# A change to a kernel

A Trainium2 kernel in raw Bass. Each change is traced through the code before it is run; then its result is given, and at the end why.

## The inputs

From the reference program:

~~~python
kernel_name = 'mk_flamingo_gated_d1_seqx_r2_3d3e7c'
~~~

The reference program's inputs, by name, type and shape:

~~~text
x: float32 [8, 224, 1024]
ctx_2048: float32 [8, 750, 1024]
g_xattn: float32 [1]
g_ffn: float32 [1]
L0_xattn_Wq: float32 [1024, 1024]
L0_xattn_Wk: float32 [1024, 1024]
L0_xattn_Wv: float32 [1024, 1024]
L0_ffn_w1: float32 [2816, 1024]
L0_ffn_w2: float32 [2816, 1024]
L0_ffn_w3: float32 [1024, 2816]
~~~

## The kernel

This version passes the check below. Parts that the changes do not touch are left out, as marked.

~~~python
from contextlib import ExitStack
import concourse.bass as bass
from concourse import mybir
ALU = mybir.AluOpType
ACT = mybir.ActivationFunctionType
AX_X = mybir.AxisListType.X
F32 = mybir.dt.float32
F32R = mybir.dt.float32r
F16 = mybir.dt.float16
BF16 = mybir.dt.bfloat16
P = 128
B, S, D = 8, 224, 1024
SK = 750
NH, DH = 32, 32
F = 2816
KC = D // P
TOK = B * S
NT = TOK // P
KT, KW = 6, 125
G, HG = 4, 8
GC = HG * DH
# ... lines 22 to 31 stand in the diff
CH = ((0, 512), (512, 512), (1024, 512), (1536, 256))
MP = 2 * P
NM = TOK // MP
WPAIRS = 3 * FJ // 2
LN_EPS, RMS_EPS, Q_EPS = 1e-5, 1e-6, 1e-8
SCALE = float(DH) ** -0.5
ROOT = float(DH) ** 0.5
LN128 = 4.852030263919617
def wait(eng, sem, n):
# ... lines 41 to 47 stand in the diff
    hid_d = nc.dram_tensor("hidden", [P, FJ, 2, TOK], F16, kind="Internal").ap()
    top = ExitStack()
    def sem(name):
        return top.enter_context(nc.semaphore(name))
    def sb(scope, name, shape, dt):
        return scope.enter_context(nc.sbuf_tensor(name, shape, dt))
    with top:
        ident = sb(top, "ident", [P, P], F32)
        identh = sb(top, "identh", [P, P], F16)
        ones = sb(top, "ones", [P, P], F32)
        mhalf = sb(top, "mhalf", [P, 16], F32)
        mone = sb(top, "mone", [P, HG], F32)
# ... lines 60 to 66 left out
        oraw = sb(top, "oraw", [P, 2, 2, HG, VW], F32)
        osum = sb(top, "osum", [P, HG, DH], F32)
        oinv = sb(top, "oinv", [P, HG], F32)
        oatt = sb(top, "oatt", [P, 2, 2, HG, DH], F32)
# ... lines 71 to 74 left out
        ps = top.enter_context(nc.psum_tensor("ps", [P, 8, 512], F32))
        def bank(b, dt=F32):
            v = ps[:, b, :]
            return v if dt == F32 else v.bitcast(dt)
# ... lines 79 to 82 left out
        pa = ExitStack()
        wqraw = sb(pa, "wqraw", [P, 4, D], F32)
        wqhi = sb(pa, "wqhi", [P, KC, D], F32R)
        wqlo = sb(pa, "wqlo", [P, KC, D], F32R)
        xraw = sb(pa, "xraw", [P, 2, D], F32)
        xn = sb(pa, "xn", [P, D], F32)
        xhi = sb(pa, "xhi", [P, 2, D], F32R)
# ... lines 90 to 97 stand in the diff
        xrs = sb(pa, "xrs", [P, 2, 1], F32)
        qss = sb(pa, "qss", [P, 16], F32)
        qms = sb(pa, "qms", [P, 16], F32)
        qrs = sb(pa, "qrs", [P, 16], F32)
        pa.close()
        pb = ExitStack()
        craw = sb(pb, "craw", [P, 3, KC, KW], F32)
        chi = sb(pb, "chi", [P, 2, KC, KW], F32R)
        clo = sb(pb, "clo", [P, 2, KC, KW], F32R)
        kst = sb(pb, "kst", [P, 2, HG, SK], F16)
        val = sb(pb, "val", [P, 2, KT, HG, VW], BF16)
        qT = sb(pb, "qT", [P, 2, HG, S], F16)
        pf = sb(pb, "pf", [P, 6, 2 * S], F32)
        phi = sb(pb, "phi", [P, 6, 2, S], F16)
# ... lines 112 to 122 stand in the diff
        def ln_slot_memory(scope, n):
            return (sb(scope, f"cx{n}", [LT, D], F32), sb(scope, f"ca{n}", [LT, D], F32),
                    sb(scope, f"cn{n}", [LT, 2, D], F16))
        ln_mem = {2: ln_slot_memory(top, 2), 3: ln_slot_memory(top, 3)}
        early = ExitStack()
        ln_mem[1] = ln_slot_memory(early, 1)
# ... lines 129 to 132 left out
        xnTh = sb(pc, "xnTh", [P, KC, TOK], F16)
        xnTl = sb(pc, "xnTl", [P, KC, TOK], F16)
        stage = sb(pc, "stage", [LT, 4, 2, D], F16)
# ... lines 136 to 140 left out
        hh = sb(pc, "hh", [P, 2, 2, 512], F16)
        pc.close()
        pd = ExitStack()
        hid1 = sb(pd, "hid1", [P, FJ, 2, MP], F16)
        x1b = sb(pd, "x1b", [P, 2, D], F32)
        sb(pd, "unused", [P, 2 * KC * TOK * 2 // 4 - FJ * MP - 2 * D], F32)
        hid = (sb(pd, "hid0", [P, FJ, 2, MP], F16), hid1)
# ... lines 148 to 156 left out
        xhi_ready = sem("xhi_ready"); xlo_ready = sem("xlo_ready")
        q_ready = sem("q_ready"); qsq_ready = sem("qsq_ready"); qss_ready = sem("qss_ready")
        qms_ready = sem("qms_ready"); qrs_ready = sem("qrs_ready"); qhat_ready = sem("qhat_ready")
        qhi_ready = sem("qhi_ready"); qlo_ready = sem("qlo_ready"); qT_ready = sem("qT_ready")
        qTa_ready = sem("qTa_ready"); qTb_ready = sem("qTb_ready")
        q_saved = [sem(f"q_saved{i}") for i in range(2)]
# ... lines 163 to 173 stand in the diff
        plo_ready = sem("plo_ready"); pv_done = sem("pv_done"); o_ready = sem("o_ready")
        pool_step = sem("pool_step"); att_ready = sem("att_ready")
        att_saved = [sem(f"att_saved{i}") for i in range(2)]
        gsum_ready = sem("gsum_ready"); gmat_ready = sem("gmat_ready")
        gall_ready = sem("gall_ready"); thr_step = sem("thr_step")
        lx_in = [sem(f"lx_in{i}") for i in range(4)]
# ... lines 180 to 197 left out
        def units(eng, unit, group=None):
            for u in range(U):
                if group and u % B == 0:
                    group(u // B)
                unit(u, u % 2, min(u, 2), u % B, u // B, u >= (G - 1) * B + LNLAG)
            unit(U, 0, U, None, None, False)
            unit(U + 1, 1, U + 1, None, None, False)
        def projects(k):
            return k < U
        def attends(k, r, lag):
            return (k >= 2 or (k == 1 and r >= lag)) and k <= U or (k == U + 1 and r < lag)
        def behind(k, t, n):
            if k == 0:
                return t >= n
            return k < U or (k == U and t < n)
        LN_FIRST = {10: 2, 11: 4, 12: 7, 13: 8}
        LN_SLOT = {10: 2, 11: 3, 12: 1, 13: 0, 14: 2, 15: 3}
        def ln_tiles(u, k, t, ln, stage):
            after = {"add": 0, "stats": 1, "norm": 2, "low": 2 if ln else 3}[stage]
            if ln:
                i = 2 * (u - (G - 1) * B - LNLAG)
                return [i + h for h in range(2) if t - 3 * h == after]
            return [i for i, n in LN_FIRST.items() if k >= U and n == (k - U) * KT + t - after]
# ... lines 221 to 229 left out
        def phase_b_over(eng):
            eng.wait_ge(pv_done, NQ * U)
            eng.wait_ge(o_ready, 8 * U)
# ... lines 233 to 235 left out
        def _(sp):
# ... lines 237 to 239 left out
            for kc in range(KC):
                if kc >= 4:
                    sp.wait_ge(wqlo_ready, kc - 3)
                sp.dma_start(wqraw[:, kc % 4, :], wq_d[:, kc, :]).then_inc(wq_in[kc % 4], 16)
            sp.dma_start(wkraw[:, :, :], wkv_d[0, :, :, :]).then_inc(wk_in, 16)
            def save_q(h, i, c):
# ... lines 246 to 253 stand in the diff
                    sp.dma_start(xraw[:, par, :], x_d[i + 2, :, :]).then_inc(x_in[par], 16)
                if not (isinstance(i, int) and i == 0):
                    save_q(2 * i - 2, i - 1, 0)
                    save_q(2 * i - 1, i - 1, 1)
            def load_ctx(T, slot, idx):
                wait(sp, clo_ready, T - 2)
# ... lines 260 to 263 left out
                load_ctx(t, t, t)
            for c in range(2):
                save_q(2 * NT - 2 + c, NT - 1, c)
            for c in range(2):
                sp.wait_ge(q_saved[c], 32 * NT)
# ... lines 269 to 277 stand in the diff
                    sp.dma_start(wraw[:, 1 - s, m, :], wffn_d[m * (FJ // 2) + j, :, s, :]).then_inc(w_in[s], 16)
            def ln_load(i):
                s, b = ln_slot(i), i // 2
                if ln_slot(i) == 0:
                    sp.wait_ge(wklo_ready, KC * G)
                else:
                    sp.wait_ge(kv_ready, KT * U)
                sp.wait_ge(att_saved[b % 2], 32 * (((G - 1) * B + b) // 2 + 1) - (16 if i == NL - 2 else 0))
                wait(sp, ln_saved[s], 32 * ln_uses(i))
                cx, ca, _ = ln_mem[s]
                sp.dma_start(cx[:, :], x_d.rearrange("i p d -> (i p) d")[i * LT:i * LT + LT, :]
                             ).then_inc(lx_in[s], 16)
                for g in range(G):
                    r0 = LT * (i % 2)
                    sp.dma_start(ca[:, GC * g:GC * g + GC], att_d[g * B + b, r0:r0 + LT, :]).then_inc(lx_in[s], 16)
            def ln_save(i):
                s = ln_slot(i)
                _, ca, cn = ln_mem[s]
# ... lines 296 to 311 stand in the diff
                            i = 2 * (b - LNLAG) + t // 4
                            if i:
                                ln_save(i - 1)
                            ln_load(i)
                        if t == 2:
                            if k >= 2:
                                sp.wait_ge(gsum_ready, u * 2 - 2)
# ... lines 319 to 328 stand in the diff
                    save_att(U - 2, 0)
# ... lines 330 to 336 stand in the diff
            def prefetch_w(g):
                sp.wait_ge(wklo_ready, KC * g)
                sp.dma_start(wkraw[:, :, :], wkv_d[g, :, :, :]).then_inc(wk_in, 16)
            for u in range(U):
                g = u // B
                unit_b(u, u % 2, min(u, 2), u % B, g, u >= (G - 1) * B + LNLAG)
                if u == 0 or (u % B == 1 and 0 < g < G - 1):
                    prefetch_w(g + 1)
            unit_b(U, 0, U, None, None, False)
            unit_b(U + 1, 1, U + 1, None, None, False)
# ... lines 347 to 355 left out
            save_att(U - 1, 1, (0,))
# ... lines 357 to 359 left out
            save_att(U - 1, 1, (1,))
# ... lines 361 to 372 left out
            def load_hid(m, par):
                sp.dma_start(hid[par][:, :, :, :], hid_d[:, :, :, bass.ds(m * MP, MP)]).then_inc(hid_in[par], 16)
            def save_hid(j, s, last=False):
                for c, (c0, n) in enumerate(CH):
# ... lines 377 to 382 left out
                    sp.dma_start(hid_d[:, j, :, c0:c0 + n], hh[:, c % 2, :, 0:n]).then_inc(hid_saved[c % 2], 16)
# ... lines 384 to 392 left out
            def load_x1(m, tt):
                sp.dma_start(x1b[:, tt, :], x1_d[bass.ds(m * MP + tt * P, P), :]).then_inc(x1_in[tt], 16)
            def save_out(m, tt):
                sp.wait_ge(ob_ready, m * 2 + tt + 1)
                sp.dma_start(out_d[bass.ds(m * MP + tt * P, P), :], ob[:, tt, :]).then_inc(out_saved[tt], 16)
            load_hid(1, 1)
            for tt in range(2):
                load_x1(0, tt)
            def step_d(m, par, more_x1, more_hid):
# ... lines 402 to 404 left out
                for tt in range(2):
                    save_out(m, tt)
                    if more_x1:
                        load_x1(m + 1, tt)
# ... lines 409 to 414 left out
            for tt in range(2):
                sp.wait_ge(out_saved[tt], 16 * NM)
        @block.gpsimd
        def _(pool):
            pool.memset(ident[:, :], 0.0).then_inc(pool_step, 1)
            pool.memset(identh[:, :], 0.0).then_inc(pool_step, 1)
# ... lines 421 to 424 left out
            pool.memset(rmseps[:, :], DH * RMS_EPS).then_inc(consts_ready, 1)
            pool.wait_ge(pool_step, 2)
            for m in (ident, identh):
# ... lines 428 to 453 left out
            def k_rstd(T):
                pool.wait_ge(kss_ready, T + 1)
                wait(pool, krs_ready, T)
                pool.tensor_tensor(kms[0:KW, :], kss[0:KW, :], rmseps[0:KW, 0:HG], ALU.add
                                   ).then_inc(kms_ready, 1)
                pool.wait_ge(kms_ready, T + 1)
                wait(pool, khat_ready, T)
                pool.tensor_tensor(krs[0:KW, :], kms[0:KW, :], mhalf[0:KW, 0:HG], ALU.pow
# ... lines 462 to 468 stand in the diff
                    pool.wait_ge(o_ready, a * 8 + 8)
                    wait(pool, att_saved[par], (a - par) * 16)
                wait(pool, att_ready, a * 2 + qt)
                pool.tensor_tensor(osum[0:n, :, :], o[:, :, 0:DH], o[:, :, 2 * DH:3 * DH], ALU.add
                                   ).then_inc(o_step, 1)
                pool.wait_ge(o_step, done + 1)
                pool.tensor_tensor(osum[0:n, :, :], osum[0:n, :, :], o[:, :, DH:2 * DH], ALU.add
                                   ).then_inc(o_step, 1)
                pool.tensor_tensor(oinv[0:n, :], o[:, :, 3 * DH], mone[0:n, :], ALU.pow).then_inc(o_step, 1)
                pool.wait_ge(o_step, done + 3)
                pool.tensor_tensor(oinv[0:n, :], oinv[0:n, :], tanhs[0:n, 0:1].to_broadcast([n, HG]), ALU.mult
                                   ).then_inc(o_step, 1)
                pool.wait_ge(o_step, done + 4)
                pool.tensor_tensor(oatt[0:n, par, qt, :, :], osum[0:n, :, :],
                                   oinv[0:n, :].unsqueeze(2).to_broadcast([n, HG, DH]), ALU.mult
                                   ).then_inc(att_ready, 1)
            def ln_add(i):
                s = ln_slot(i)
                cx, ca, _ = ln_mem[s]
# ... lines 488 to 496 left out
            def ln_low(i):
                cx, _, cn = ln_mem[ln_slot(i)]
                pool.wait_ge(cnh_ready, i + 1)
                pool.tensor_tensor(cn[:, 1, :], cx[:, :], cn[:, 0, :], ALU.subtract).then_inc(cnl_ready, 1)
            def unit_b(u, par, k, b, g, ln):
                for t in range(KT):
                    if behind(k, t, 1):
                        k_rstd(u * KT + (t - 1))
# ... lines 505 to 521 left out
        def _(act):
            act.wait_ge(gates_in, 16)
            act.activation(tanhs[:, :], gates[:, :], ACT.Tanh).then_inc(tanh_ready, 1)
            def x_high(i, par):
                act.wait_ge(xT_ready, i + 1)
                wait(act, q_ready, 2 * (i - 1))
                act.activation(xhi[:, par, :], ps[:, 0:2, :].rearrange("p b n -> p (b n)"), ACT.Copy
                               ).then_inc(xhi_ready, 1)
            x_high(0, 0)
            for kc in range(KC):
                act.wait_ge(wq_in[kc % 4], 16 * (kc // 4 + 1))
                act.activation(wqhi[:, kc, :], wqraw[:, kc % 4, :], ACT.Copy).then_inc(wqhi_ready, 1)
            def w_high(g, kcs=range(KC)):
                act.wait_ge(wk_in, g * 16 + 16)
                if g:
                    act.wait_ge(kv_ready, g * (B * KT))
                for kc in kcs:
                    act.activation(wkhi[:, kc, :], wkraw[:, kc, :], ACT.Copy).then_inc(wkhi_ready, 1)
            def half(h, c):
                b = 2 + c
                act.wait_ge(q_ready, h + 1)
                wait(act, qss_ready, h)
                act.activation(qsq[:, :, :], bank(b).rearrange("p (h d) -> p h d", d=DH), ACT.Square
                               ).then_inc(qsq_ready, 1)
# ... lines 546 to 559 stand in the diff
                for c in range(2):
                    h = 2 * i + c
                    half(h, c)
                    if not first:
                        half_out(h - 2, i - 1, c)
                    if c == 0 and (not last or last == NT - 2):
# ... lines 566 to 574 left out
            def ln_high(i):
                cx, _, cn = ln_mem[ln_slot(i)]
                act.wait_ge(cn_ready, i + 1)
                act.activation(cn[:, 0, :], cx[:, :], ACT.Copy).then_inc(cnh_ready, 1)
            def ctx_high(T, par, slot, use):
                act.wait_ge(ctx_in[slot], use)
                wait(act, kv_ready, T - 1)
                act.activation(chi[:, par, :, :], craw[:, slot, :, :], ACT.Copy).then_inc(chi_ready, 1)
# ... lines 583 to 586 left out
            def unit_b(u, par, k, b, g, ln):
                for r in range(NQ):
                    t, j = r // 4, r % 4
                    Tb = u * KT + (t - 1)
                    pt = (par * KT + t - 1) % 2
                    vt = (t - 1) % KT
                    vp = par if t >= 1 else 1 - par
                    def value_high():
                        wait(act, pv_done, (u - 1) * NQ - 2 if t == 1 else (u - 1) * NQ if t > 1
                             else (u - 2) * NQ)
                        act.activation(val[0:KW, vp, vt, :, DH:2 * DH],
                                       bank(pt)[0:KW, GC:2 * GC].rearrange("p (h d) -> p h d", d=DH),
                                       ACT.Copy).then_inc(v1_ready, 1)
                    if j == 0 and behind(k, t, 1):
                        act.wait_ge(kv_ready, Tb + 1)
                        wait(act, kss_ready, Tb)
                        act.activation(ksq[0:KW, :, :],
                                       bank(pt)[0:KW, 0:GC].rearrange("p (h d) -> p h d", d=DH), ACT.Square
# ... lines 605 to 607 left out
                    if j == 1 and projects(k):
                        tn = par * KT + t + 1
                        slot = tn % 3
                        uses = (u - par) * 32 + 16 * (tn // 3 + 1)
                        ctx_high(u * KT + (t + 1), tn % 2, slot, uses)
                    if j == 3 and behind(k, t, 1):
                        act.wait_ge(vres_ready, Tb + 1)
                        act.activation(val[0:KW, vp, vt, :, 2 * DH:3 * DH], vres[0:KW, :, :], ACT.Copy
# ... lines 616 to 634 stand in the diff
                        R = (u - 1) * NQ + e
                        act.wait_ge(p_ready, R + 1)
                        if not (k == 1 and e < 6):
                            act.wait_ge(pv_done, R - 5)
                        act.activation(phi[0:KW, e % 6, :, :],
                                       pf[0:KW, e % 6, :].rearrange("p (t n) -> p t n", t=2), ACT.Copy
                                       ).then_inc(phi_ready, 1)
                    if attends(k, r, SHIFT):
                        e = r - SHIFT
                        R = (u - 1) * NQ + e
                        act.wait_ge(s_ready, R + 1)
                        if not (k == 1 and e < 6):
                            act.wait_ge(plo_ready, R - 5)
                        act.activation(pf[0:KW, e % 6, :], bank(3 + e % 3)[0:KW, 0:2 * S], ACT.Exp,
# ... lines 649 to 656 left out
            def x_out(i):
                act.wait_ge(cnT_ready, i + 1)
                act.activation(xnTh[:, :, i * LT:i * LT + LT],
                               bank(4 + 2 * (i % 2), F16).rearrange("p (k n) -> p k n", n=P)[:, :, 0:LT],
                               ACT.Copy).then_inc(xnTh_ready, 1)
            def hidden(j, first):
                for c, (c0, n) in enumerate(CH):
# ... lines 664 to 671 left out
                    act.activation(sg[:, c % 2, 0:n], bank(c % 2)[:, 0:n], ACT.Sigmoid).then_inc(sg_ready, 1)
# ... lines 673 to 675 left out
                    act.activation(hh[:, c % 2, 0, 0:n], hf[:, c % 2, 0:n], ACT.Copy).then_inc(hh_ready, 1)
# ... lines 677 to 680 left out
        def _(dve):
# ... lines 682 to 689 left out
            def x_norm2(i, par):
                dve.wait_ge(xrs_ready, i + 1)
                wait(dve, xT_ready, i)
                dve.tensor_scalar(xn[:, :], xraw[:, par, :], bag[:, par, 0:1], xrs[:, par, :], ALU.subtract,
                                  ALU.mult).then_inc(xn_ready, 1)
            def x_low(i, par):
                dve.wait_ge(xhi_ready, i + 1)
                dve.tensor_tensor(xlo[:, par, :], ps[:, 0:2, :].rearrange("p b n -> p (b n)"),
                                  xhi[:, par, :].bitcast(F32), ALU.subtract).then_inc(xlo_ready, 1)
# ... lines 699 to 702 left out
            for kc in range(KC):
                dve.wait_ge(wqhi_ready, kc + 1)
                dve.tensor_tensor(wqlo[:, kc, :], wqraw[:, kc % 4, :], wqhi[:, kc, :].bitcast(F32),
                                  ALU.subtract).then_inc(wqlo_ready, 1)
            x_norm2(1, 1)
            def w_low(g, kcs=range(KC)):
                for kc in kcs:
                    dve.wait_ge(wkhi_ready, g * KC + (kc + 1))
                    dve.tensor_tensor(wklo[:, kc, :], wkraw[:, kc, :], wkhi[:, kc, :].bitcast(F32),
                                      ALU.subtract).then_inc(wklo_ready, 1)
# ... lines 713 to 715 left out
                dve.tensor_reduce(qss[:, :], qsq[:, :, :], AX_X, ALU.add).then_inc(qss_ready, 1)
            def half_norm(h, c):
                dve.wait_ge(qrs_ready, h + 1)
                wait(dve, qlo_ready, h)
                dve.scalar_tensor_tensor(out=qhat[:, :, :], in0=bank(2 + c).rearrange("p (h d) -> p h d", d=DH),
                                         scalar=ROOT, in1=qrs[:, :].unsqueeze(2).to_broadcast([P, 16, DH]),
# ... lines 722 to 735 stand in the diff
                for c in range(2):
                    h = 2 * i + c
                    half_sums(h)
                    if not (first and c == 0):
                        half_low(h - 1, 1 - c)
                    if not first:
# ... lines 742 to 757 left out
            dve.memset(val[:, :, :, :, 3 * DH:VW], 1.0).then_inc(v3_ready, 1)
# ... lines 759 to 767 left out
            def ln_norm(i):
                s = ln_slot(i)
                cx, ca, _ = ln_mem[s]
                dve.wait_ge(lrs_ready, i + 1)
                dve.tensor_scalar(cx[:, :], ca[:, :], cag[:, s, 0:1], crs[:, s, :], ALU.subtract, ALU.mult
                                  ).then_inc(cn_ready, 1)
            def ctx_low(T, par, slot):
                dve.wait_ge(chi_ready, T + 1)
                dve.tensor_tensor(clo[:, par, :, :], craw[:, slot, :, :], chi[:, par, :, :].bitcast(F32),
                                  ALU.subtract).then_inc(clo_ready, 1)
# ... lines 778 to 781 left out
            def quantise(j, pair, s, ms=range(3)):
                dve.wait_ge(w_in[s], pair * 48 + 48)
                for m in ms:
# ... lines 785 to 798 left out
                    dve.scalar_tensor_tensor(out=dst, in0=wraw[:, 1 - s, m, :], scalar=thr[:, 1, m:m + 1],
                                             in1=wneg[:, :], op0=ALU.is_gt, op1=ALU.subtract
# ... lines 801 to 805 left out
            def thresholds():
                dve.wait_ge(gall_ready, 1)
                dve.tensor_scalar(thr[:, 0, :], bank(0)[:, 0:3], 1.0 / (F * D), Q_EPS, ALU.mult, ALU.add
# ... lines 809 to 813 left out
            def unit_b(u, par, k, b, g, ln):
                for r in range(NQ):
                    t, j = r // 4, r % 4
                    Tb = u * KT + (t - 1)
                    pt = (par * KT + t - 1) % 2
                    vt = (t - 1) % KT
                    vp = par if t >= 1 else 1 - par
                    if k == U and r == 20:
                        weight_sums()
                    if k == U + 1 and r == 4:
                        thresholds()
                    if k == U + 1 and r == 6:
# ... lines 826 to 834 stand in the diff
                        dve.tensor_reduce(kss[0:KW, :], ksq[0:KW, :, :], AX_X, ALU.add).then_inc(kss_ready, 1)
                    if j == (2 if t == 1 else 1) and behind(k, t, 1):
                        dve.wait_ge(v1_ready, Tb + 1)
                        if k or t > 1:
                            dve.wait_ge(v3_ready, Tb + 1)
                        dve.tensor_tensor(vres[0:KW, :, :],
                                          bank(pt)[0:KW, GC:2 * GC].rearrange("p (h d) -> p h d", d=DH),
                                          val[0:KW, vp, vt, :, DH:2 * DH], ALU.subtract
                                          ).then_inc(vres_ready, 1)
                    if j == 1 and projects(k):
                        tn = par * KT + t + 1
                        ctx_low(u * KT + (t + 1), tn % 2, tn % 3)
                    if j == 2 and behind(k, t, 1):
                        dve.wait_ge(krs_ready, Tb + 1)
                        wait(dve, klo_ready, Tb)
                        dve.scalar_tensor_tensor(
                            out=khat[0:KW, :, :], in0=bank(pt)[0:KW, 0:GC].rearrange("p (h d) -> p h d", d=DH),
                            scalar=ROOT, in1=krs[0:KW, :].unsqueeze(2).to_broadcast([KW, HG, DH]),
                            op0=ALU.mult, op1=ALU.mult).then_inc(khat_ready, 1)
# ... lines 854 to 864 stand in the diff
                                          val[0:KW, vp, vt, :, 2 * DH:3 * DH], ALU.subtract
                                          ).then_inc(v3_ready, 1)
                    if r in (7, 15) and k <= U:
                        a = r // 8
                        if a == 0:
                            dve.wait_ge(gw_in[par], (u - par) * 8 + 16)
                        dve.tensor_reduce(gsum[:, bass.ds(u * 2 + a, 1)], gbuf[:, par, a, :], AX_X, ALU.add,
                                          apply_absolute_value=True).then_inc(gsum_ready, 1)
                    if attends(k, r, SHIFT + 1):
                        e = r - SHIFT - 1
                        dve.wait_ge(phi_ready, (u - 1) * NQ + e + 1)
                        dve.tensor_tensor(plo[0:KW, e % 6, :, :],
                                          pf[0:KW, e % 6, :].rearrange("p (t n) -> p t n", t=2),
                                          phi[0:KW, e % 6, :, :], ALU.subtract).then_inc(plo_ready, 1)
# ... lines 879 to 887 left out
            def x_out(i):
                dve.wait_ge(cnT_ready, i + 1)
                dve.tensor_copy(xnTl[:, :, i * LT:i * LT + LT],
                                bank(5 + 2 * (i % 2), F16).rearrange("p (k n) -> p k n", n=P)[:, :, 0:LT]
                                ).then_inc(xnTl_ready, 1)
            def hidden(j, first):
                for c, (c0, n) in enumerate(CH):
# ... lines 895 to 902 left out
                    dve.tensor_tensor(hf[:, c % 2, 0:n], bank(2 + c % 2)[:, 0:n], sg[:, c % 2, 0:n], ALU.mult
                                      ).then_inc(hf_ready, 1)
                    dve.wait_ge(hh_ready, m + 1)
                    dve.tensor_tensor(hh[:, c % 2, 1, 0:n], hf[:, c % 2, 0:n], hh[:, c % 2, 0, 0:n],
                                      ALU.subtract).then_inc(hl_ready, 1)
# ... lines 908 to 925 left out
            def result(m, par, first):
                for tt in range(2):
                    dve.wait_ge(y_ready, m * 2 + tt + 1)
                    dve.wait_ge(x1_in[tt], m * 16 + 16)
                    if not first:
                        dve.wait_ge(out_saved[tt], m * 16)
                    b0 = 4 * par + 2 * tt
                    dve.scalar_tensor_tensor(out=ob[:, tt, :], in0=ps[:, b0:b0 + 2, :].rearrange("p b n -> p (b n)"),
                                             scalar=tanhs[:, 1:2], in1=x1b[:, tt, :], op0=ALU.mult,
# ... lines 935 to 940 left out
        def _(pe):
            pe.wait_ge(consts_ready, 7)
            def x_transpose(i):
                pe.wait_ge(xn_ready, i + 1)
                wait(pe, xlo_ready, i)
                for kc in range(KC):
                    mm = pe.transpose(ps[:, kc // 4, (kc % 4) * P:(kc % 4) * P + P],
                                      xn[:, kc * P:kc * P + P], ident[:, :])
                mm.then_inc(xT_ready, 1)
            def q_half(h, i, par, c, first):
                pe.wait_ge(xlo_ready, i + 1)
                wait(pe, qhat_ready, h - 1)
                for kc in range(KC):
                    if first:
                        pe.wait_ge(wqlo_ready, kc + 1)
                    cols = slice(512 * c, 512 * c + 512)
                    for n, (a, w) in enumerate(((xhi, wqhi), (xhi, wqlo), (xlo, wqhi))):
                        mm = pe.matmul(bank(2 + c), a[:, par, kc * P:kc * P + P], w[:, kc, cols],
                                       start=(kc == 0 and n == 0), stop=(kc == KC - 1 and n == 2))
                mm.then_inc(q_ready, 1)
            def q_stack(h, c):
# ... lines 962 to 971 stand in the diff
                first = isinstance(i, int) and i == 0
                for c in range(2):
                    q_half(2 * i + c, i, par, c, first and c == 0)
                    if not first:
                        q_stack(2 * i - 2 + c, c)
# ... lines 977 to 983 left out
            def unit_b(u, par, k, b, g, ln):
                for r in range(NQ):
                    t, j = r // 4, r % 4
                    T = u * KT + t
                    pt = (par * KT + t) % 2
                    if k == U + 1 and r == 0:
                        pe.wait_ge(gmat_ready, 1)
                        pe.matmul(bank(0)[:, 0:3], ones[:, :], gmat[:, :], start=True, stop=True
                                  ).then_inc(gall_ready, 1)
                    if projects(k):
                        if j == 0:
                            pe.wait_ge(clo_ready, T + 1)
                            if k >= 1 or t >= 2:
                                wait(pe, khat_ready, T - 1)
                                wait(pe, vres_ready, T - 1)
                        for kc in (2 * j, 2 * j + 1):
                            if t == 0 and par == 0 and (k == 0 or not (isinstance(g, int) and g == 0)) and not ln:
                                pe.wait_ge(wklo_ready, g * KC + (kc + 1))
                            for n, (a, w) in enumerate(((chi, wkhi), (chi, wklo), (clo, wkhi))):
                                mm = pe.matmul(bank(pt)[0:KW, :], a[:, pt, kc, :], w[:, kc, :],
                                               start=(kc == 0 and n == 0), stop=(kc == KC - 1 and n == 2))
                        if j == 3:
                            mm.then_inc(kv_ready, 1)
                    if attends(k, r, SHIFT):
                        e = r - SHIFT
# ... lines 1009 to 1018 stand in the diff
                            kt = 2 * c + n
                            mm = pe.matmul(bank(3 + e % 3)[0:KW, S * n:S * n + S],
                                           kst[:, ap, hd, KW * kt:KW * kt + KW], qT[:, ap, hd, :],
                                           start=True, stop=True)
                        mm.then_inc(s_ready, 1)
                    if attends(k, r, SHIFT + LAG):
                        e = r - SHIFT - LAG
                        ap = 1 - par if e >= 0 else par
                        hd, c = (e % NQ) // 3, e % 3
                        R = (u - 1) * NQ + e
                        sl = e % 6
                        pair = hd // 2
                        if e == 0:
                            pe.wait_ge(v3_ready, u * KT + 1)
# ... lines 1033 to 1058 stand in the diff
            phase_b_over(pe)
            def xn_transpose(i):
                pe.wait_ge(stage_in[i % 4], 16 * (i // 4 + 1))
                wait(pe, xnTh_ready, i - 1)
                wait(pe, xnTl_ready, i - 1)
                for part in range(2):
                    for kc in range(KC):
                        mm = pe.transpose(bank(4 + 2 * (i % 2) + part, F16)[:, kc * P:kc * P + LT],
                                          stage[:, i % 4, part, kc * P:kc * P + P], identh[0:LT, 0:LT])
                mm.then_inc(cnT_ready, 1)
            for i in X_TRANSPOSED[0]:
                xn_transpose(i)
            def hidden(j, s, first):
# ... lines 1072 to 1074 left out
                for c, (c0, n) in enumerate(CH):
                    if first:
                        pe.wait_ge(xnTh_ready, -(-(c0 + n) // LT))
                        pe.wait_ge(xnTl_ready, -(-(c0 + n) // LT))
                    if not (first and c < 2):
                        pe.wait_ge(hf_ready, j * 4 + c - 1)
                    for m in range(2):
                        o = bank(2 * m + c % 2)[:, 0:n]
                        for kc in range(KC):
                            for part, xt in enumerate((xnTh, xnTl)):
                                mm = pe.matmul(o, w12q[:, s, m, kc, :], xt[:, kc, c0:c0 + n],
                                               start=(kc == 0 and part == 0), stop=(kc == KC - 1 and part == 1))
# ... lines 1087 to 1089 left out
                    mm.then_inc(h_ready, 1)
# ... lines 1091 to 1100 left out
            def result(m, par, first):
                pe.wait_ge(hid_in[par], (m - par) * 8 + 16)
                for tt in range(2):
                    if not first:
                        pe.wait_ge(ob_ready, m * 2 + tt - 3)
                    for c in range(2):
                        for j in range(FJ):
                            for part in range(2):
                                mm = pe.matmul(bank(4 * par + 2 * tt + c),
                                               hid[par][:, j, part, P * tt:P * tt + P],
                                               w3q[:, j, 512 * c:512 * c + 512],
                                               start=(j == 0 and part == 0), stop=(j == FJ - 1 and part == 1))
                    mm.then_inc(y_ready, 1)
# ... lines 1114 to 1119 left out
def kernel(x, ctx_2048, g_xattn, g_ffn, L0_xattn_Wq, L0_xattn_Wk, L0_xattn_Wv, L0_ffn_w1, L0_ffn_w2, L0_ffn_w3):
# ... lines 1121 to 1126 left out
    wkv = wkv.reshape(G, GC, 2, KC, P).transpose(0, 4, 3, 2, 1).reshape(G, P, KC, 512)
    w12 = [np.asarray(w).reshape(FJ, P, KC, P).transpose(0, 3, 2, 1).reshape(FJ, P, D)
           for w in (L0_ffn_w1, L0_ffn_w2)]
    w3 = np.asarray(L0_ffn_w3).T.reshape(FJ, P, D)
    wffn = np.stack([*w12, w3]).reshape(WPAIRS, 2, P, D).transpose(0, 2, 1, 3)
    arrays = {
        "in_x": c(np.asarray(x).reshape(NT, P, D)),
        "in_ctx": c(np.asarray(ctx_2048).reshape(B * KT, KW, KC, P).transpose(0, 3, 2, 1)),
# ... lines 1135 to 1140 left out
    args = [nc.dram_tensor(n, a.shape, F32, kind="ExternalInput").ap() for n, a in arrays.items()]
    out = nc.dram_tensor("out", (TOK, D), F32, kind="ExternalOutput").ap()
    flamingo_kernel(nc, *args, out)
    r = run_bass_kernel_spmd(nc, [arrays], core_ids=[0])
    return r.results[0]["out"].reshape(B, S, D)
~~~

## The check

Each version is built for the chip and then run in the instruction-level simulator with its race detector on. The run must end, and the outputs must be finite and agree with the reference within bounds. A version can fail by a data race, a semaphore race, a deadlock, NaN or inf, wrong values, a read of memory that it has not written, or a refusal by the build. The simulator fills memory that was never written with NaN and refuses most reads of bytes that still belong to an earlier tile.

## Change 1, to the kernel above

~~~diff
--- before.py
+++ after.py
@@ -22,10 +22,14 @@
 U = G * B
 NQ = 4 * KT
 VW = 3 * DH + 1
-SHIFT = 5
+SHIFT = 7
 LAG = 3
+OLAG = SHIFT + LAG + 6
+NP = HG // 2
+HD2 = 2 * DH
 LNLAG = 3
-QROWS = (P, S - P)
+QCOLS = (slice(0, P), slice(S - P, S))
+QSAVED = ((0, P), (2 * P - S, P))
 LT = 112
 NL = TOK // LT
 FJ = F // P
@@ -41,7 +45,7 @@
     if not isinstance(n, int) or n > 0:
         eng.wait_ge(sem, n)
 def flamingo_kernel(nc, x_d, ctx_d, wq_d, wkv_d, wffn_d, gates_d, out_d):
-    qst_d = nc.dram_tensor("q_stacks", [G, P, HG, TOK], F16, kind="Internal").ap()
+    qst_d = nc.dram_tensor("q_pairs", [G, NP, P, TOK], F16, kind="Internal").ap()
     att_d = nc.dram_tensor("attention", [U, S, GC], F32, kind="Internal").ap()
     cn_d = nc.dram_tensor("x1_normalised", [TOK, 2, D], F16, kind="Internal").ap()
     x1_d = nc.dram_tensor("x_after_attention", [TOK, D], F32, kind="Internal").ap()
@@ -90,8 +94,8 @@
         xlo = sb(pa, "xlo", [P, 2, D], F32R)
         qsq = sb(pa, "qsq", [P, 16, DH], F32)
         qhat = sb(pa, "qhat", [P, 16, DH], F32)
-        qnat = sb(pa, "qnat", [P, 2, 16, 4, DH], F16)
-        qTs = sb(pa, "qTs", [P, 2, 16, P], F16)
+        qnat = sb(pa, "qnat", [P, 2, 16, 2, DH], F16)
+        qTs = sb(pa, "qTs", [P, 2, 2 * NP, P], F16)
         bst = sb(pa, "bst", [P, 2, 6], F32)
         bag = sb(pa, "bag", [P, 2, 2], F32)
         vep = sb(pa, "vep", [P, 1], F32)
@@ -112,11 +116,12 @@
         plo = sb(pb, "plo", [P, 6, 2, S], F16)
         ksq = sb(pb, "ksq", [P, HG, DH], F32)
         khat = sb(pb, "khat", [P, HG, DH], F32)
-        knat = sb(pb, "knat", [P, 2, HG, 4, DH], F16)
+        knat = sb(pb, "knat", [P, 2, HG, 2, DH], F16)
         vres = sb(pb, "vres", [P, HG, DH], F32)
         kss = sb(pb, "kss", [P, HG], F32)
         kms = sb(pb, "kms", [P, HG], F32)
         krs = sb(pb, "krs", [P, HG], F32)
+        kpair = sb(pb, "kpair", [P, 2, NP, SK], F16)
         gbuf = sb(pb, "gbuf", [P, 2, 2, D], F32)
         pb.close()
         ab.close()
@@ -163,11 +168,12 @@
         wk_in = sem("wk_in"); wkhi_ready = sem("wkhi_ready"); wklo_ready = sem("wklo_ready")
         ctx_in = [sem(f"ctx_in{i}") for i in range(3)]
         q_in = [sem(f"q_in{i}") for i in range(2)]
+        kst_in = [[sem(f"kst_in{i}_{h}") for h in range(2)] for i in range(2)]
         gw_in = [sem(f"gw_in{i}") for i in range(2)]
         chi_ready = sem("chi_ready"); clo_ready = sem("clo_ready"); kv_ready = sem("kv_ready")
         ksq_ready = sem("ksq_ready"); kss_ready = sem("kss_ready"); kms_ready = sem("kms_ready")
         krs_ready = sem("krs_ready"); khat_ready = sem("khat_ready"); khi_ready = sem("khi_ready")
-        klo_ready = sem("klo_ready"); kT_ready = sem("kT_ready"); kst_ready = sem("kst_ready")
+        klo_ready = sem("klo_ready"); kT_ready = sem("kT_ready"); kpair_ready = sem("kpair_ready")
         v1_ready = sem("v1_ready"); vres_ready = sem("vres_ready"); v2_ready = sem("v2_ready")
         v3_ready = sem("v3_ready")
         s_ready = sem("s_ready"); p_ready = sem("p_ready"); phi_ready = sem("phi_ready")
@@ -246,8 +252,8 @@
                 sp.wait_ge(qTa_ready, h + 1)
                 sp.wait_ge(qTb_ready, h + 1)
                 for g in range(2):
-                    sp.dma_start(qst_d[2 * c + g, :, :, bass.ds(i * P, P)],
-                                 qTs[:, c, HG * g:HG * g + HG, :]).then_inc(q_saved[c], 16)
+                    sp.dma_start(qst_d[2 * c + g, :, :, i * P:i * P + P].rearrange("p r t -> r p t"),
+                                 qTs[:, c, NP * g:NP * g + NP, :]).then_inc(q_saved[c], 16)
             def step_a(i, par, last):
                 if not last:
                     sp.wait_ge(xn_ready, i + 1)
@@ -269,9 +275,10 @@
             def save_att(a, par, qts=(0, 1)):
                 sp.wait_ge(att_ready, 2 * a + 1 + qts[-1])
                 for qt in qts:
-                    n = QROWS[qt]
-                    sp.dma_start(att_d[a, qt * P:qt * P + n, :],
-                                 oatt[0:n, par, qt, :, :].rearrange("p h d -> p (h d)")
+                    r0, r1 = QSAVED[qt]
+                    q0 = QCOLS[qt].start
+                    sp.dma_start(att_d[a, q0 + r0:q0 + r1, :],
+                                 oatt[r0:r1, par, qt, :, :].rearrange("p h d -> p (h d)")
                                  ).then_inc(att_saved[par], 16)
             def load_w(j, s):
                 for m in range(3):
@@ -296,16 +303,34 @@
                 sp.wait_ge(cnl_ready, i + 1)
                 sp.dma_start(x1_d[i * LT:i * LT + LT, :], ca[:, :]).then_inc(ln_saved[s], 16)
                 sp.dma_start(cn_d[i * LT:i * LT + LT, :, :], cn[:, :, :]).then_inc(ln_saved[s], 16)
+            def stack_k(v, part):
+                t0, t1 = ((0, 4), (4, KT))[part]
+                sp.wait_ge(kpair_ready, v * KT + t1)
+                if v >= 2:
+                    sp.wait_ge(s_ready, (v - 1) * NQ)
+                for i in range(2):
+                    for s in range(2):
+                        sp.dma_start(kst[HD2 * i:HD2 * i + HD2, v % 2, s:HG:2, KW * t0:KW * t1],
+                                     kpair[HD2 * s:HD2 * s + HD2, v % 2, :, KW * t0:KW * t1]
+                                     ).then_inc(kst_in[v % 2][part], 16)
             def unit_b(u, par, k, b, g, ln):
                 if projects(k):
                     for t in range(KT):
                         if k or t >= 3:
                             load_ctx(u * KT + t, (par * KT + t) % 3, b * KT + t)
+                        if t == 3 and k >= 1:
+                            stack_k(u - 1, 0)
+                        if t == 4 and k >= 1:
+                            stack_k(u - 1, 1)
                         if t == KT - 1:
                             if k >= 2:
                                 sp.wait_ge(s_ready, (u - 1) * NQ)
-                            sp.dma_start(qT[:, par, :, :],
-                                         qst_d[g, :, :, bass.ds(b * S, S)]).then_inc(q_in[par], 16)
+                            for i in range(4):
+                                for s in range(2):
+                                    r0 = HD2 * s + DH * (i // 2)
+                                    sp.dma_start(qT[DH * i:DH * i + DH, par, s:HG:2, :],
+                                                 qst_d[g, :, r0:r0 + DH, b * S:b * S + S].rearrange("p r t -> r p t")
+                                                 ).then_inc(q_in[par], 16)
                         if t == 1 and k >= 2 and not (isinstance(u, int) and u == 2):
                             save_att(u - 3, 1 - par)
                         if ln and t in (1, 4):
@@ -319,10 +344,12 @@
                             sp.dma_start(gbuf[:, par, :, :], wffn_d[u, :, :, :]).then_inc(gw_in[par], 16)
                 if k == U:
                     load_ctx(U * KT, 0, 0)
+                    stack_k(U - 1, 0)
                     sp.wait_ge(gsum_ready, 2 * U - 2)
                     sp.dma_start(gbuf[:, 0, :, :], wffn_d[U, :, :, :]).then_inc(gw_in[0], 16)
                 if k == U:
                     save_att(U - 3, 1)
+                    stack_k(U - 1, 1)
                     for i in (10, 11):
                         ln_load(i)
                     ln_save(9)
@@ -330,7 +357,9 @@
                     for i in (12, 13):
                         ln_load(i)
                     sp.wait_ge(gsum_ready, 2 * WPAIRS)
-                    sp.wait_ge(kst_ready, KT * U)
+                    for i in range(2):
+                        for h in range(2):
+                            sp.wait_ge(kst_in[i][h], 64 * (U // 2))
                     load_w(0, 0)
                     ln_save(10)
                     ln_save(11)
@@ -462,7 +491,7 @@
                                    ).then_inc(krs_ready, 1)
             o_step = sem("o_step")
             def attend_out(a, par, qt):
-                n = QROWS[qt]
+                n = P
                 o = oraw[0:n, par, qt, :, :]
                 done = a * 8 + 4 * qt
                 if qt == 0:
@@ -546,14 +575,12 @@
             def half_high(h, c):
                 act.wait_ge(qhat_ready, h + 1)
                 wait(act, qT_ready, h - 1)
-                act.activation(qnat[:, c, :, 0:4:2, :],
-                               qhat[:, :, :].unsqueeze(2).to_broadcast([P, 16, 2, DH]), ACT.Copy
-                               ).then_inc(qhi_ready, 1)
+                act.activation(qnat[:, c, :, 0, :], qhat[:, :, :], ACT.Copy).then_inc(qhi_ready, 1)
             def half_out(h, i, c):
                 act.wait_ge(qT_ready, h + 1)
                 if not isinstance(i, int) or i > 0:
                     act.wait_ge(q_saved[c], i * 32)
-                act.activation(qTs[:, c, 0:8, :], bank(4 + 2 * c, F16).rearrange("p (h n) -> p h n", n=P),
+                act.activation(qTs[:, c, 0:NP, :], bank(4 + 2 * c, F16).rearrange("p (h n) -> p h n", n=P)[:, 0:NP, :],
                                ACT.Copy).then_inc(qTa_ready, 1)
             def step_a(i, par, last):
                 first = isinstance(i, int) and i == 0
@@ -616,19 +643,17 @@
                                        ).then_inc(v2_ready, 1)
                         act.wait_ge(khat_ready, Tb + 1)
                         wait(act, kT_ready, Tb - 1)
-                        act.activation(knat[0:KW, pt, :, 0:2, :],
-                                       khat[0:KW, :, :].unsqueeze(2).to_broadcast([KW, HG, 2, DH]),
-                                       ACT.Copy).then_inc(khi_ready, 1)
-                    if r % 6 == 2 and attends(k, r, 14):
-                        w = (r - 14) // 6
+                        act.activation(knat[0:KW, pt, :, 0, :], khat[0:KW, :, :], ACT.Copy).then_inc(khi_ready, 1)
+                    if (r - OLAG) % 6 == 0 and attends(k, r, OLAG):
+                        w = (r - OLAG) // 6
                         pr, op = (w % 4), (par if w < 0 else 1 - par)
                         act.wait_ge(pv_done, (u - 1) * NQ + 6 * w + 6)
                         if w == 0:
                             wait(act, att_ready, (u - 2) * 2)
-                        for qt, n in enumerate(QROWS):
+                        for qt in range(2):
                             c0 = 2 * VW * qt
-                            act.activation(oraw[0:n, op, qt, 2 * pr:2 * pr + 2, :],
-                                           bank(6 + pr % 2)[0:n, c0:c0 + 2 * VW].rearrange(
+                            act.activation(oraw[:, op, qt, 2 * pr:2 * pr + 2, :],
+                                           bank(6 + pr % 2)[:, c0:c0 + 2 * VW].rearrange(
                                                "p (h d) -> p h d", d=VW), ACT.Copy).then_inc(o_ready, 1)
                     if attends(k, r, SHIFT + 1):
                         e = r - SHIFT - 1
@@ -722,14 +747,14 @@
                                          op0=ALU.mult, op1=ALU.mult).then_inc(qhat_ready, 1)
             def half_low(h, c):
                 dve.wait_ge(qhi_ready, h + 1)
-                dve.tensor_tensor(qnat[:, c, :, 1:4:2, :],
-                                  qhat[:, :, :].unsqueeze(2).to_broadcast([P, 16, 2, DH]),
-                                  qnat[:, c, :, 0:4:2, :], ALU.subtract).then_inc(qlo_ready, 1)
+                dve.tensor_tensor(qnat[:, c, :, 1, :], qhat[:, :, :], qnat[:, c, :, 0, :], ALU.subtract
+                                  ).then_inc(qlo_ready, 1)
             def half_out(h, i, c):
                 dve.wait_ge(qT_ready, h + 1)
                 if not isinstance(i, int) or i > 0:
                     dve.wait_ge(q_saved[c], i * 32)
-                dve.tensor_copy(qTs[:, c, 8:16, :], bank(5 + 2 * c, F16).rearrange("p (h n) -> p h n", n=P)
+                dve.tensor_copy(qTs[:, c, NP:2 * NP, :],
+                                bank(5 + 2 * c, F16).rearrange("p (h n) -> p h n", n=P)[:, 0:NP, :]
                                 ).then_inc(qTb_ready, 1)
             def step_a(i, par, last):
                 first = isinstance(i, int) and i == 0
@@ -826,9 +851,8 @@
                         quantise(0, 0, 0, (0, 1))
                     if j == 0 and behind(k, t, 2):
                         dve.wait_ge(khi_ready, Tb)
-                        dve.tensor_tensor(knat[0:KW, 1 - pt, :, 2:4, :],
-                                          khat[0:KW, :, :].unsqueeze(2).to_broadcast([KW, HG, 2, DH]),
-                                          knat[0:KW, 1 - pt, :, 0:2, :], ALU.subtract).then_inc(klo_ready, 1)
+                        dve.tensor_tensor(knat[0:KW, 1 - pt, :, 1, :], khat[0:KW, :, :],
+                                          knat[0:KW, 1 - pt, :, 0, :], ALU.subtract).then_inc(klo_ready, 1)
                     if j == 0 and behind(k, t, 1):
                         dve.wait_ge(ksq_ready, Tb + 1)
                         wait(dve, krs_ready, Tb)
@@ -854,11 +878,12 @@
                     if j == 2 and behind(k, t, 2):
                         tt = (t - 2) % KT
                         kp = par if t >= 2 else 1 - par
+                        v = u if t >= 2 else u - 1
                         dve.wait_ge(kT_ready, Tb)
-                        wait(dve, s_ready, (u - 1) * NQ if t >= 2 else (u - 2) * NQ)
-                        dve.tensor_copy(kst[:, kp, :, tt * KW:tt * KW + KW],
-                                        bank(2, F16).rearrange("p (h n) -> p h n", n=P)[:, :, 0:KW]
-                                        ).then_inc(kst_ready, 1)
+                        wait(dve, kst_in[kp][tt // 4], 64 * (v // 2))
+                        dve.tensor_copy(kpair[:, kp, :, tt * KW:tt * KW + KW],
+                                        bank(2, F16).rearrange("p (h n) -> p h n", n=P)[:, 0:NP, 0:KW]
+                                        ).then_inc(kpair_ready, 1)
                     if j == 3 and behind(k, t, 1):
                         dve.wait_ge(v2_ready, Tb + 1)
                         dve.tensor_tensor(val[0:KW, vp, vt, :, 0:DH], vres[0:KW, :, :],
@@ -962,10 +987,10 @@
                 pe.wait_ge(qlo_ready, h + 1)
                 wait(pe, qTa_ready, h - 1)
                 wait(pe, qTb_ready, h - 1)
-                for n in range(16):
-                    b = 4 + 2 * c + n // 8
-                    mm = pe.transpose(bank(b, F16)[:, (n % 8) * P:(n % 8) * P + P],
-                                      qnat[:, c, n, :, :].rearrange("p a d -> p (a d)"), identh[:, :])
+                for n in range(2 * NP):
+                    b = 4 + 2 * c + n // NP
+                    mm = pe.transpose(bank(b, F16)[:, (n % NP) * P:(n % NP) * P + P],
+                                      qnat[:, c, 2 * n:2 * n + 2, :, :].rearrange("p h a d -> p (h a d)"), identh[:, :])
                 mm.then_inc(qT_ready, 1)
             x_transpose(0)
             def step_a(i, par, last):
@@ -1009,10 +1034,10 @@
                         ap = 1 - par if e >= 0 else par
                         hd, c = (e % NQ) // 3, e % 3
                         R = (u - 1) * NQ + e
-                        if e in (0, 1, 2):
-                            pe.wait_ge(kst_ready, (u - 1) * KT + 2 * c + 2)
+                        if e in (0, 2):
+                            pe.wait_ge(kst_in[ap][e // 2], 64 * ((u - 1) // 2 + 1))
                         if e == 0:
-                            pe.wait_ge(q_in[ap], (u - 1 - ap) * 8 + 16)
+                            pe.wait_ge(q_in[ap], 128 * ((u - 1) // 2 + 1))
                         if not (k == 1 and e < 3):
                             pe.wait_ge(p_ready, R - 2)
                         for n in range(2):
@@ -1033,26 +1058,25 @@
                         if e % 6 == 0 and not (k == 1 and e < 12):
                             pe.wait_ge(o_ready, (u - 1) * 8 + 2 * (e // 6) - 2)
                         pe.wait_ge(plo_ready, R + 1)
-                        for qt, nq in enumerate(QROWS):
+                        for qt, q in enumerate(QCOLS):
                             c0 = 2 * VW * qt + VW * (hd % 2)
                             o = bank(6 + pair % 2)
                             for n in range(2):
                                 kt = 2 * c + n
-                                q = slice(P * qt, P * qt + nq)
-                                mm = pe.matmul(o[0:nq, c0:c0 + VW], phi[0:KW, sl, n, q], val[0:KW, ap, kt, hd, :],
+                                mm = pe.matmul(o[:, c0:c0 + VW], phi[0:KW, sl, n, q], val[0:KW, ap, kt, hd, :],
                                                start=(e % 6 == 0 and qt == 0 and n == 0), stop=False,
                                                skip_group_check=True)
-                                mm = pe.matmul(o[0:nq, c0 + DH:c0 + VW], plo[0:KW, sl, n, q],
+                                mm = pe.matmul(o[:, c0 + DH:c0 + VW], plo[0:KW, sl, n, q],
                                                val[0:KW, ap, kt, hd, DH:VW], start=False,
                                                stop=(e % 6 == 5 and n == 1), skip_group_check=True)
                         mm.then_inc(pv_done, 1)
                     if j == 1 and behind(k, t, 2):
                         pn = pt
                         pe.wait_ge(klo_ready, T - 1)
-                        wait(pe, kst_ready, T - 2)
-                        for h in range(HG):
+                        wait(pe, kpair_ready, T - 2)
+                        for h in range(NP):
                             mm = pe.transpose(bank(2, F16)[:, h * P:h * P + KW],
-                                              knat[0:KW, pn, h, :, :].rearrange("p a d -> p (a d)"),
+                                              knat[0:KW, pn, 2 * h:2 * h + 2, :, :].rearrange("p h a d -> p (h a d)"),
                                               identh[0:KW, 0:KW])
                         mm.then_inc(kT_ready, 1)
             units(pe, unit_b)
~~~

### Trace

**Step 1. Hunks in order.**
- Constants: SHIFT 5→7; new OLAG=16, NP=4, HD2=64; QROWS becomes QCOLS (0:128, 96:224) and QSAVED ((0,128),(32,128)).
- `qst_d` becomes [G,4,128,TOK]; `qnat`, `qTs` and `knat` halve; `kpair` (12000 B) is added.
- Semaphores `kst_in[2][2]` and `kpair_ready` replace `kst_ready`.
- SP: `save_q` is rearranged, `save_att` uses QSAVED, `stack_k` is new, the qT load becomes eight DMAs, and the tail waits on `kst_in`.
- Pool: n = P.
- ACT: plain hi copies, half-bank `half_out`, and output copies at r = 4, 10, 16, 22.
- DVE: plain lo subtractions; `kpair` written from bank 2.
- PE: head-pair transposes, new waits for scores, 128-row PV.

**Step 2. Do the head layouts still give the four products?** `knat[...,2h:2h+2,:,:]` is 2·2·32 = 128 contiguous columns, so bank 2 holds row 64s+32a+d for head 2h+s, with a=0 hi and a=1 lo. `stack_k` copies rows 64s..64s+63 to rows 64i.. of heads `s:HG:2`, so kst rows read hi, lo, hi, lo. The q load takes `r0 = HD2*s + DH*(i//2)`: s=1, i=2 gives 96, the lo rows of the odd head. qT reads hi, hi, lo, lo. The products are hh, lh, hl, ll, the same set as before. Source and destination are [32,4,224] and [64,4,500]; partitions stay in dim 0.

**Step 3. Does the q side store the right pairs?** n runs 0..7, bank 4+2c+n//4, slot n%4. ACT copies slots 0..3 to `qTs` 0..3 and DVE to 4..7. `save_q` sends 4g..4g+3 to group 2c+g. "p r t -> r p t" makes [128,4,128] on both sides. There are still two DMAs per half, so `q_saved` counts stay 32 per i.

**Step 4. Semaphore counts.** `stack_k` issues 4 DMAs, so each `kst_in[v%2][part]` gains 64. PE in unit u attends v=u-1 and waits 64·((u-1)//2+1): u=1 gives 64, u=3 gives 128, u=32 gives 1024. DVE, before writing `kpair` of v, waits 64·(v//2): v=2 gives 64, the completed stack of v=0. q_in gains 8·16=128 and its wait is 128·((u-1)//2+1). The Trainium skill on DMA warns that a count shared by two transfers can be met early; here the v+2 stack first waits `s_ready, (v-1)*NQ` in its own numbering, which means all of v's scores, hence PE is past its wait. The q load has the same `s_ready` guard. No partial count can be met by the next use.

**Step 5. kst overwrite and read.** For v=2 the SP waits s_ready 24, all scores of v=0. PE waits part 0 at e=0 and part 1 at e=2. e=0 and 1 use tiles 0..3, inside columns 0..499; e=2 uses tiles 4 and 5. That matches `((0, 4), (4, KT))`.

**Step 6. Could SP, DVE and PE form a cycle over stacks?** In unit u, part 0 needs kpair through tile 3 of u-1, copied at t=5 there. Part 1 needs tile 5, copied at DVE r=6. PE first needs part 1 at r=9. `load_ctx(u*6+4)` before it needs clo of tile u*6+1, DVE r=1. In ln units `stack_k(u-1, 1)` is issued before the ln save at t=4. At k=U both stacks are issued after earlier work only. No cycle is visible.

**Step 7. The shifted pipeline.** Exp of e runs at r=7+e, phi and plo at 8+e, PV at 10+e. Output copies: r=4 is w=-2, pr=2, waiting pv (u-1)·24-6, and PV e=17 falls at r=3. r=10 is w=-1, with e=23 at r=9. r=16 is w=0, with e=5 at r=15. At k=U+1, r<16 leaves r=4 and 10, the last two windows. PE's bank reuse at r=10+6w needs the copy made at r=4+6w. It closes.

**Step 8. ACT `value_high` against later phi.** For t=1 it waits pv_done (u-1)·24-2, PV e=21, now at PE r=7, needing phi e=21, which ACT issues at r=5. For t=2 it waits PV e=23 (PE r=9), with phi e=23 at r=7, before r=8; PE r=9 needs kst part 1 from DVE r=6, available. For t=1 the call must lie after phi in r=5, or at r=6. The call lines are left out. DVE's `j == (2 if t == 1 else 1)` shows it is deferred for t=1, and the named helper suggests more than one call place. A call early in r=5 would deadlock; the printed lines do not show one.

**Step 9. PV and rows.** phi columns 96:224 are 128 stationary columns; output columns end at 388 of 512. The one start per window at qt=0, n=0 clears the bank over all four quadrants; other columns then overwrite first and accumulate after, as the PSUM page of the Trainium skill states. The plo columns fall inside those phi has just set. ACT copies all 128 rows, so Pool reads written bytes. `save_att` stores rows 32..127 at 128..223, with no overlap.

**Step 10. Bank 2 and knat.** PE waits `kpair_ready, T - 2` before overwriting bank 2. DVE waits kT_ready before reading. ACT's hi write waits kT_ready Tb-1. F16 transposes of 125 columns pad column 125, which is never read.

**Step 11. Aliased memory.** kpair sits over phase A's xlo to qnat if the scopes share a base; its first write waits kT_ready, and PE finished the q transposes earlier in its in-order stream. gbuf and kst DMAs follow `sp.wait_ge(q_saved[c], 32 * NT)`. At the tail `load_w` waits for every kst_in, which covers the kpair reads and, through kT, knat. pb grows 12000-2048 = 9952 B; the whole total cannot be formed.

**Step 12. The tail at k=U+1.** DVE's `quantise` at r=6 now precedes plo of e=22 and 23, where formerly all plo had been issued. If its destination overlays pf, kst or qT this would race; that placement is left out. Its load waits for `gsum_ready, 2 * WPAIRS` in the printed SP order, which DVE reaches at r=15 of unit U, before this `quantise`, so no wait cycle shows.

**Step 13. Weighing.** Layouts, counts and reuse close. The riskiest new access is the SP DMA into kst, closed by `sp.wait_ge(s_ready, (v - 1) * NQ)` and by PE's two kst_in waits. Residual risks are a deadlock through the unseen `value_high` call, then a tail race or space. The forecast is a pass.

Verdict before the run: it passes the check (chance of passing: 70 in 100).

### Result

The version passed the check.

## Why change 1 passed

A near version failed with a semaphore race:

~~~text
SemaphoreRace: SP (I-246) increments semaphore 139:kst_in0 from 64 to 80 and is not ordered after PE (I-20642)'s wait for it >= 64, which can be met by SP (I-237) (incremented it to 16), SP (I-238) (incremented it to 32), SP (I-239) (incremented it to 48), SP (I-240) (incremented it to 64) and also by SP (I-238) (incremented it to 32), SP (I-239) (incremented it to 48), SP (I-240) (incremented it to 64) and this update: on hardware the wait may pass after either.
~~~

From that version to this one:

~~~diff
--- before.py
+++ after.py
@@ -169,5 +169,5 @@
         ctx_in = [sem(f"ctx_in{i}") for i in range(3)]
         q_in = [sem(f"q_in{i}") for i in range(2)]
-        kst_in = [sem(f"kst_in{i}") for i in range(2)]
+        kst_in = [[sem(f"kst_in{i}_{h}") for h in range(2)] for i in range(2)]
         gw_in = [sem(f"gw_in{i}") for i in range(2)]
         chi_ready = sem("chi_ready"); clo_ready = sem("clo_ready"); kv_ready = sem("kv_ready")
@@ -313,5 +313,5 @@
                         sp.dma_start(kst[HD2 * i:HD2 * i + HD2, v % 2, s:HG:2, KW * t0:KW * t1],
                                      kpair[HD2 * s:HD2 * s + HD2, v % 2, :, KW * t0:KW * t1]
-                                     ).then_inc(kst_in[v % 2], 16)
+                                     ).then_inc(kst_in[v % 2][part], 16)
             def unit_b(u, par, k, b, g, ln):
                 if projects(k):
@@ -321,5 +321,5 @@
                         if t == 3 and k >= 1:
                             stack_k(u - 1, 0)
-                        if t == KT - 1 and k >= 1:
+                        if t == 4 and k >= 1:
                             stack_k(u - 1, 1)
                         if t == KT - 1:
@@ -359,5 +359,6 @@
                     sp.wait_ge(gsum_ready, 2 * WPAIRS)
                     for i in range(2):
-                        sp.wait_ge(kst_in[i], 128 * (U // 2))
+                        for h in range(2):
+                            sp.wait_ge(kst_in[i][h], 64 * (U // 2))
                     load_w(0, 0)
                     ln_save(10)
@@ -880,5 +881,5 @@
                         v = u if t >= 2 else u - 1
                         dve.wait_ge(kT_ready, Tb)
-                        wait(dve, kst_in[kp], 128 * (v // 2))
+                        wait(dve, kst_in[kp][tt // 4], 64 * (v // 2))
                         dve.tensor_copy(kpair[:, kp, :, tt * KW:tt * KW + KW],
                                         bank(2, F16).rearrange("p (h n) -> p h n", n=P)[:, 0:NP, 0:KW]
@@ -1035,5 +1036,5 @@
                         R = (u - 1) * NQ + e
                         if e in (0, 2):
-                            pe.wait_ge(kst_in[ap], 128 * ((u - 1) // 2) + 64 * (e // 2 + 1))
+                            pe.wait_ge(kst_in[ap][e // 2], 64 * ((u - 1) // 2 + 1))
                         if e == 0:
                             pe.wait_ge(q_in[ap], 128 * ((u - 1) // 2 + 1))
~~~

The riskiest point is the K stack's semaphore. `stack_k` sends each unit's K pairs in two parts of four DMAs, and PE starts scores after part 0 alone. The Trainium skill on DMA states the deciding rule: two DMAs in flight sharing a semaphore can fill each other's count, because their engines finish independently.

The near version declared `kst_in = [sem(f"kst_in{i}") for i in range(2)]`, one semaphore for both parts. PE waited `128 * ((u - 1) // 2) + 64 * (e // 2 + 1)`, which is 64 at u=1, e=0. The message shows I-237 to I-240 raising it to 64 and I-246 to 80, with nothing ordering I-246 after PE's wait. I-246 is likely the first DMA of part 1. Three part 0 DMAs and I-246 also reach 64, so PE could read kst columns not yet landed.

Here `kst_in[v % 2][part]` gives each part its own count, and PE waits `kst_in[ap][e // 2]` for `64 * ((u - 1) // 2 + 1)`. At u=1 that is 64, all four DMAs of that part and no others. The next use of the pair, v=2, first passes `sp.wait_ge(s_ready, (v - 1) * NQ)`, 24, which needs every score of v=0. PE is by then past its waits on that unit, so later increments cannot meet them.

The trace in hindsight. The forecast was right. Step 4 decided it: it applied the shared-count warning to `kst_in[v%2][part]`, and its values 64, 128 and 1024 for u=1, 3 and 32 recount correctly, as does the `s_ready` guard of 24 for v=2.

Step 8 rested on the unseen `value_high` call, step 11 on the scopes sharing a base and on an unformed space total, step 12 on the unseen placement of what `quantise` writes. The pass settles, for the build and simulator, that none of these gives a deadlock, a reported race or a lack of space. It shows nothing further about the chip.

To carry over. When a load is split so that a consumer may start after its first part, check that each part has its own semaphore, or that the later part's increments are ordered after the consumer's wait or after the increments which that wait counts. Check the same order for the next use of each semaphore. Without such an order, a cumulative count short of the total of both parts does not tell which DMAs have landed.
